# Group-norm mean moved out of the per-chunk path: value weights centred once per head, and PSUM evacuation of the turned attention output shifted from DVE to ACT

A Trainium2 kernel in raw Bass, reviewed for correctness before it was run.

## The reference

~~~python
import numpy as np
import jax
import jax.numpy as jnp
def _softmax(x, axis=-1):
    return jax.nn.softmax(x, axis=axis)
def _gelu(x):
    return jax.nn.gelu(x, approximate=True)
def _silu(x):
    return jax.nn.silu(x)
def _sigmoid(x):
    return jax.nn.sigmoid(x)
def _layernorm(x, axis=-1, eps=1e-05):
    m = jnp.mean(x, axis=axis, keepdims=True)
    v = jnp.var(x, axis=axis, keepdims=True)
    return (x - m) / jnp.sqrt(v + eps)
def _scatter_add(tgt, idx, src, axis=0):
    return tgt.at[idx].add(src)
def _segment_sum(src, seg, n):
    return jax.ops.segment_sum(src, seg, n)
kernel_name = 'mk_macaron_d1_jaxref_r8_2306fb'
def setup_inputs(seed: int=0):
    np.random.seed(seed)
    _w = jnp.asarray
    def _L0_attn_setup():
        import jax, jax.numpy as jnp
        import numpy as np
        NHEADS = 16
        SCALE_BASE = 512.0
        EPS = 1e-05
        def _rotate_every_two(x):
            x1 = x[..., ::2]
            x2 = x[..., 1::2]
            return jnp.stack([-x2, x1], axis=-1).reshape(x.shape)
        def _xpos(x, offset=0):
            B, T, C = x.shape
            dim_scale = (jnp.arange(0, C, 2, dtype=jnp.float32) + 0.4 * C) / (1.4 * C)
            pos = jnp.arange(offset, offset + T, dtype=jnp.float32)
            scale = dim_scale[None, :] ** (pos[:, None] / SCALE_BASE)
            inv_freq = 1.0 / 10000.0 ** (jnp.arange(0, C, 2, dtype=jnp.float32) / C)
            sinusoid = pos[:, None] * inv_freq[None, :]
            sin = jnp.repeat(jnp.sin(sinusoid) * scale, 2, axis=-1)
            cos = jnp.repeat(jnp.cos(sinusoid) * scale, 2, axis=-1)
            return x * cos[None] + _rotate_every_two(x) * sin[None]
        def _decay_mask(H, T, dtype):
            gamma = 1.0 - 2.0 ** (-5.0 - jnp.arange(H, dtype=jnp.float32))
            idx = jnp.arange(T)
            diff = idx[:, None] - idx[None, :]
            exp = jnp.where(diff >= 0, diff, 0).astype(jnp.float32)
            mask = jnp.where(diff[None] >= 0, gamma[:, None, None] ** exp[None], 0.0)
            return (mask.astype(dtype), gamma)
        key = jax.random.key(seed)
        ks = jax.random.split(key, 4)
        B, T, C = (4, 128, 256)
        s = 0.02
        return {'x': jax.random.normal(ks[0], (B, T, C), dtype=jnp.float32), 'w_qkv': jax.random.normal(ks[1], (C, 3 * C), dtype=jnp.float32) * s, 'w_g': jax.random.normal(ks[2], (C, C), dtype=jnp.float32) * s, 'w_proj': jax.random.normal(ks[3], (C, C), dtype=jnp.float32) * s, 'gn_weight': jnp.ones((C,), dtype=jnp.float32), 'gn_bias': jnp.zeros((C,), dtype=jnp.float32)}
    _L0_attn_in = _L0_attn_setup()
    def _L0_ffn_setup():
        import jax, jax.numpy as jnp
        import numpy as np
        B, S, H, I = (1, 64, 256, 768)
        def _quantized_matmul(x, w, scale):
            wq = w.astype(jnp.float8_e4m3fn).astype(x.dtype)
            y = jnp.einsum('bsi,io->bso', x, wq)
            return y * scale
        key = jax.random.key(seed)
        ks = jax.random.split(key, 7)
        return {'x': jax.random.normal(ks[0], (B, S, H), dtype=jnp.float32), 'gate_w': jax.random.normal(ks[1], (H, I), dtype=jnp.float32) * 0.02, 'up_w': jax.random.normal(ks[2], (H, I), dtype=jnp.float32) * 0.02, 'down_w': jax.random.normal(ks[3], (I, H), dtype=jnp.float32) * 0.02, 'gate_scale': jax.random.uniform(ks[4], (I,), dtype=jnp.float32, minval=0.5, maxval=1.5), 'up_scale': jax.random.uniform(ks[5], (I,), dtype=jnp.float32, minval=0.5, maxval=1.5), 'down_scale': jax.random.uniform(ks[6], (H,), dtype=jnp.float32, minval=0.5, maxval=1.5)}
    _L0_ffn_in = _L0_ffn_setup()
    _d = {'L0_attn_x': _L0_attn_in['x'], 'L0_attn_w_qkv': _L0_attn_in['w_qkv'], 'L0_attn_w_g': _L0_attn_in['w_g'], 'L0_attn_w_proj': _L0_attn_in['w_proj'], 'L0_attn_gn_weight': _L0_attn_in['gn_weight'], 'L0_attn_gn_bias': _L0_attn_in['gn_bias'], 'L0_ffn_gate_w': _L0_ffn_in['gate_w'], 'L0_ffn_up_w': _L0_ffn_in['up_w'], 'L0_ffn_down_w': _L0_ffn_in['down_w'], 'L0_ffn_gate_scale': _L0_ffn_in['gate_scale'], 'L0_ffn_up_scale': _L0_ffn_in['up_scale'], 'L0_ffn_down_scale': _L0_ffn_in['down_scale']}
    _x0 = _d['L0_attn_x']
    _d['L0_attn_x'] = jax.random.normal(jax.random.fold_in(jax.random.key(seed), 1), (1, 1024, 256), dtype=_x0.dtype)
    del _x0
    return _d
def reference(L0_attn_x, L0_attn_w_qkv, L0_attn_w_g, L0_attn_w_proj, L0_attn_gn_weight, L0_attn_gn_bias, L0_ffn_gate_w, L0_ffn_up_w, L0_ffn_down_w, L0_ffn_gate_scale, L0_ffn_up_scale, L0_ffn_down_scale):
    def _L0_attn_ref(x, w_qkv, w_g, w_proj, gn_weight, gn_bias):
        import jax, jax.numpy as jnp
        import numpy as np
        NHEADS = 16
        SCALE_BASE = 512.0
        EPS = 1e-05
        def _rotate_every_two(x):
            x1 = x[..., ::2]
            x2 = x[..., 1::2]
            return jnp.stack([-x2, x1], axis=-1).reshape(x.shape)
        def _xpos(x, offset=0):
            B, T, C = x.shape
            dim_scale = (jnp.arange(0, C, 2, dtype=jnp.float32) + 0.4 * C) / (1.4 * C)
            pos = jnp.arange(offset, offset + T, dtype=jnp.float32)
            scale = dim_scale[None, :] ** (pos[:, None] / SCALE_BASE)
            inv_freq = 1.0 / 10000.0 ** (jnp.arange(0, C, 2, dtype=jnp.float32) / C)
            sinusoid = pos[:, None] * inv_freq[None, :]
            sin = jnp.repeat(jnp.sin(sinusoid) * scale, 2, axis=-1)
            cos = jnp.repeat(jnp.cos(sinusoid) * scale, 2, axis=-1)
            return x * cos[None] + _rotate_every_two(x) * sin[None]
        def _decay_mask(H, T, dtype):
            gamma = 1.0 - 2.0 ** (-5.0 - jnp.arange(H, dtype=jnp.float32))
            idx = jnp.arange(T)
            diff = idx[:, None] - idx[None, :]
            exp = jnp.where(diff >= 0, diff, 0).astype(jnp.float32)
            mask = jnp.where(diff[None] >= 0, gamma[:, None, None] ** exp[None], 0.0)
            return (mask.astype(dtype), gamma)
        B, T, C = x.shape
        H = NHEADS
        D = C // H
        qkv = x @ w_qkv
        q, k, v = jnp.split(qkv, 3, axis=-1)
        q = _xpos(q, offset=0)
        k = _xpos(k, offset=0)
        q = q.reshape(B, T, H, D).transpose(0, 2, 1, 3)
        k = k.reshape(B, T, H, D).transpose(0, 2, 1, 3)
        v = v.reshape(B, T, H, D).transpose(0, 2, 1, 3)
        mask, _ = _decay_mask(H, T, x.dtype)
        scores = jnp.einsum('bhtd,bhsd->bhts', q, k) * D ** (-0.5)
        scores = scores * mask[None]
        y = jnp.einsum('bhts,bhsd->bhtd', scores, v)
        yg = y.transpose(0, 2, 1, 3).reshape(B * T, H, D)
        mu = jnp.mean(yg, axis=-1, keepdims=True)
        var = jnp.var(yg, axis=-1, keepdims=True)
        yn = (yg - mu) / jnp.sqrt(var + EPS)
        yn = yn.reshape(B * T, C) * gn_weight[None] + gn_bias[None]
        yn = yn.reshape(B, T, C)
        out = jax.nn.silu(x @ w_g) * yn
        return out @ w_proj
    def _L0_ffn_ref(x, gate_w, up_w, down_w, gate_scale, up_scale, down_scale):
        import jax, jax.numpy as jnp
        import numpy as np
        B, S, H, I = (1, 64, 256, 768)
        def _quantized_matmul(x, w, scale):
            wq = w.astype(jnp.float8_e4m3fn).astype(x.dtype)
            y = jnp.einsum('bsi,io->bso', x, wq)
            return y * scale
        gate = jax.nn.silu(_quantized_matmul(x, gate_w, gate_scale))
        up = _quantized_matmul(x, up_w, up_scale)
        fuse = gate * up
        return _quantized_matmul(fuse, down_w, down_scale)
    x = L0_attn_x
    x = x + 0.5 * _L0_ffn_ref(_layernorm(x, axis=-1), L0_ffn_gate_w, L0_ffn_up_w, L0_ffn_down_w, L0_ffn_gate_scale, L0_ffn_up_scale, L0_ffn_down_scale)
    x = x + _L0_attn_ref(_layernorm(x, axis=-1), L0_attn_w_qkv, L0_attn_w_g, L0_attn_w_proj, L0_attn_gn_weight, L0_attn_gn_bias)
    x = x + 0.5 * _L0_ffn_ref(_layernorm(x, axis=-1), L0_ffn_gate_w, L0_ffn_up_w, L0_ffn_down_w, L0_ffn_gate_scale, L0_ffn_up_scale, L0_ffn_down_scale)
    return x
_drawn_inputs = setup_inputs
def setup_inputs(seed=0):
    import zlib
    import numpy as np
    out = dict(_drawn_inputs(seed))
    spreads = {'L0_attn_gn_weight': (1.0, 0.6), 'L0_attn_gn_bias': (0.0, 0.8)}
    factors = {'L0_ffn_gate_scale': 5.296, 'L0_ffn_up_scale': 6.146, 'L0_ffn_down_scale': 5.964}
    for name, (base, spread) in spreads.items():
        noise = np.random.default_rng([zlib.crc32(name.encode()), seed]).standard_normal(out[name].shape)
        drawn = base * np.exp(spread * noise) if base else spread * noise
        out[name] = jnp.asarray(drawn.astype(out[name].dtype))
    for name, factor in factors.items():
        out[name] = (out[name] * factor).astype(out[name].dtype)
    return out
~~~

## The kernel before

This version passed the check below.

Parts that the change does not touch are left out, as marked.

~~~python
from contextlib import ExitStack
import numpy as np
import concourse.bass as bass
from concourse import mybir
F32, F32R, F16, U32 = mybir.dt.float32, mybir.dt.float32r, mybir.dt.float16, mybir.dt.uint32
ALU = mybir.AluOpType
ACT = mybir.ActivationFunctionType
AX = mybir.AxisListType
P = 128
T, C, I = 1024, 256, 768
H, D = 16, 16
NT = T // P
KC = C // P
NI = I // P
TH = 4
GT = TH * P
NG = NT // TH
HG = 4
EPS = 1e-5
EXP_BITS, HALF_BIT = 0x7F800000, 0x00400000
LIFT = 2.0 ** 20
GRID_MIN = 1.5 * 2.0 ** -6
W_SCALE = 1.125 * 2.0 ** 119
H_SCALE = 2.0 ** -90
F_SCALE = 2.0 ** -60
GRID_SLOTS = 3
X_ROOTS = 3
NORM_ON_ACT = [0, 1, 2, 3, 4, 5, 6, 7]
CUTS = [0, 128, 384, 768]
PIECES = [(m, a, b) for a, b in zip(CUTS, CUTS[1:]) for m in ("gate", "up")] + [("down", 0, 3), ("down", 3, 6)]
SUB_ON_POOL = [0, 1, 2, 4, 5, 6, 7]
# ... lines 32 to 34 left out
PRODUCTS = ([(g, i) for g in range(NG) for i in range(3)] + [(g, i) for g in range(NG) for i in range(3, NI)]
            + [(g, i) for g in range(NG, 2 * NG) for i in range(NI)])
PIECES_NEEDED = [2, 4, 4, 6, 6, 6]
REST_ON_POOL = [3, 4, 9, 10]
FUSE_SLOTS = 4
SG_SLOTS = 4
WARM_UP = 3
# ... lines 42 to 69 left out
def macaron(nc, x, w_qkv, w_g, w_proj, gn_w, gn_b, gate_w, up_w, down_w, gate_s, up_s, down_s,
            rotation_t, mask_t, out):
    with ExitStack() as ctx:
        def sb(name, shape, dt=F32):
            return ctx.enter_context(nc.sbuf_tensor(name, shape, dt))
        def sem(name):
            return ctx.enter_context(nc.semaphore(name))
# ... lines 77 to 81 left out
        wr = {m: sb(f"{m}_r", [P, KC * I], F32R) for m in ("gate", "up", "down")}
        wqkv = sb("wqkv", [P, KC, 3 * C])
        wg = sb("wg", [P, KC, C])
        wp = sb("wp", [P, KC, C])
# ... lines 86 to 95 left out
        h = sb("h", [P, TH, C])
        hh = sb("hh", [P, 2, KC, NG, GT], F32R)
        minus = sb("minus", [P, P], F32R)
        gact = sb("gact", [P, 2, GT])
        fuse = sb("fuse", [P, FUSE_SLOTS, GT])
        fhi = sb("fhi", [P, NG, NI, GT], F32R)
        flo = sb("flo", [P, NG, NI, GT], F32R)
        yd = sb("yd", [P, 2, C])
        h2 = sb("h2", [P, 2, KC, P])
        rc = sb("rc", [P, 2 * C])
        rs = sb("rs", [P, 2 * C])
        rot = sb("rot", [P, 2, 2 * C])
        qT = sb("qT", [P, 2, KC, P])
        qM = sb("qM", [P, KC, 2, P])
        kT = sb("kT", [P, KC, P])
        v2 = sb("v2", [P, 2, H, 2 * D])
        sc = sb("sc", [P, HG, KC, 2, P])
        kvm = sb("kvm", [P, KC, P])
        state = sb("state", [P, 2, KC, P])
        yT = sb("yT", [P, 2, KC, P])
        gsum = sb("gsum", [P, H])
        gd = sb("gd", [P, 2, C])
        gsq = sb("gsq", [P, C])
        gvar = sb("gvar", [P, H])
        gve = sb("gve", [P, H])
        grstd = sb("grstd", [P, 2, H])
        gn = sb("gn", [P, C])
        sg = sb("sg", [P, SG_SLOTS, KC, P])
        ga = sb("ga", [P, KC, P])
        go = sb("go", [P, KC, P])
        hhi, hlo = hh[:, 0], hh[:, 1]
        raws = {m: raw[:, i * KC * I:(i + 1) * KC * I] for i, m in enumerate(("gate", "up", "down"))}
        rotation = raw[:, 0:NT * 2 * C].rearrange("p (t c) -> p t c", t=NT)
        early = 2 * KC * I // (2 * C)
        ident, causal, own = msk[:, 0:P], msk[:, P:2 * P], msk[:, 2 * P:3 * P]
        gate_col, up_col = vec[:, 0:NI], vec[:, NI:2 * NI]
        gnw_col, gnb_col = vec[:, 2 * NI:2 * NI + KC], vec[:, 2 * NI + KC:2 * NI + 2 * KC]
        v_own = [v2[:, b].rearrange("p (a e) w -> p a (e w)", e=2).rearrange("p a (u w) -> p a u w", w=D)[:, :, 0::3]
                 for b in range(2)]
        def piece(base, q):
            m, a, b = PIECES[q]
# ... lines 137 to 143 left out
        bank = [ctx.enter_context(nc.psum_tensor(f"bank{i}", [P, 512], F32)) for i in range(8)]
# ... lines 145 to 149 left out
        b_qkT, b_turn = b_sc[0], b_sc[1]
        b_turned_y = [bank[7]] * (NT - 1) + [bank[5]]
        b_gn = [bank[7]] * (NT - 2) + [bank[6], bank[0]]
        x_in = [sem(f"x_in{n}") for n in range(3)]
        ident_in, mask_in, rows_in, ds_in = sem("ident_in"), sem("mask_in"), sem("rows_in"), sem("ds_in")
        raw_in = [sem(f"raw_in{q}") for q in range(len(PIECES))]
        wqkv_in, wg_in, wp_in, early_in, late_in, stored = (
            sem(n) for n in ("wqkv_in", "wg_in", "wp_in", "early_in", "late_in", "stored"))
        exp_done, clip_done, added, sub_dve, sub_pool, w_ready = (
            sem(n) for n in ("exp_done", "clip_done", "added", "sub_dve", "sub_pool", "w_ready"))
        shift_done, h_act, minus_done, high_taken = (sem(n) for n in ("shift_done", "h_act", "minus_done", "high_taken"))
        vec_turned, vec_done, ds_done, const_done, v_zero = (
            sem(n) for n in ("vec_turned", "vec_done", "ds_done", "const_done", "v_zero"))
        stats_done, aggr_done, ve_done, rstd_done, h_done, turned = (
            sem(n) for n in ("stats_done", "aggr_done", "ve_done", "rstd_done", "h_done", "turned"))
        hhi_done, hlo_done, gate_done, up_done, silu_done, fuse_done, fhi_done, flo_dve = (
            sem(n) for n in ("hhi_done", "hlo_done", "gate_done", "up_done", "silu_done", "fuse_done",
                             "fhi_done", "flo_dve"))
        flo_pool = sem("flo_pool")
        down_done, yd_done, x1_done, out_done = (sem(n) for n in ("down_done", "yd_done", "x1_done", "out_done"))
        h2_done, qk_done, rc_done, rs_done, rot_done, vg_done, v_done, sg_done = (
            sem(n) for n in ("h2_done", "qk_done", "rc_done", "rs_done", "rot_done", "vg_done", "v_done", "sg_done"))
        qk_turned, qk_copied, qT_copied = (sem(n) for n in ("qk_turned", "qk_copied", "qT_copied"))
        sc_done, sc_masked, y_done, kv_done, kvm_done, state_done = (
            sem(n) for n in ("sc_done", "sc_masked", "y_done", "kv_done", "kvm_done", "state_done"))
        yT_done, y_turned, gsum_done, gd_done, gsq_done, gvar_done, gve_done, grstd_done, gn_done = (
            sem(n) for n in ("yT_done", "y_turned", "gsum_done", "gd_done", "gsq_done", "gvar_done", "gve_done",
                             "grstd_done", "gn_done"))
        gn_turned, ga_done, go_done, proj_done, x2_done = (
            sem(n) for n in ("gn_turned", "ga_done", "go_done", "proj_done", "x2_done"))
        root_groups = ([(0, 2), (2, TH), (TH, NT)] + [(n, n + 1) for n in range(NT, 2 * NT)]
                       + [(2 * NT, 2 * NT + TH - 1), (2 * NT + TH - 1, 2 * NT + TH), (2 * NT + TH, 3 * NT - 2),
                          (3 * NT - 2, 3 * NT)])
        def roots_until(n):
            return next(i for i, (a, b) in enumerate(root_groups) if a <= n < b) + 1
        block = ctx.enter_context(nc.Block())
        @block.sync
        def _(sp):
            x_dram = x.rearrange("b (g t p) c -> (b g) p t c", g=NG, p=P)
            out_dram = out.rearrange("b (t p) c -> (b t) p c", p=P)
            w_dram = {"gate": gate_w.rearrange("(k p) n -> p k n", p=P), "up": up_w.rearrange("(k p) n -> p k n", p=P),
                      "down": down_w.rearrange("(k p) n -> p k n", p=P)}
            def load_piece(q):
                m, a, b = PIECES[q]
                src = w_dram[m][:, a:b, :] if m == "down" else w_dram[m][:, :, a:b]
                sp.dma_start(piece(raws[m], q), src).then_inc(raw_in[q], 16)
            sp.dma_start(xt[:, 0:2, :], x_dram[0][:, 0:2, :]).then_inc(x_in[0], 16)
# ... lines 197 to 205 left out
            sp.dma_start(ds[:, :], down_s.partition_broadcast(P)).then_inc(ds_in, 16)
            sp.dma_start(wqkv[:, :, :], w_qkv.rearrange("(k p) n -> p k n", p=P)).then_inc(wqkv_in, 16)
            sp.dma_start(wg[:, :, :], w_g.rearrange("(k p) n -> p k n", p=P)).then_inc(wg_in, 16)
            sp.dma_start(wp[:, :, :], w_proj.rearrange("(k p) n -> p k n", p=P)).then_inc(wp_in, 16)
# ... lines 210 to 221 left out
        def _(pool):
# ... lines 223 to 226 left out
            def roots(i):
                a, b = root_groups[i]
                pool.wait_ge(aggr_done, b)
                pool.tensor_scalar(ve[:, a:b], mv[:, a:b, 1], EPS, None, ALU.add).then_inc(ve_done, 1)
                pool.wait_ge(ve_done, i + 1)
                pool.tensor_tensor(rstd[:, a:b], ve[:, a:b], neg_half[:, 0:b - a], ALU.pow).then_inc(rstd_done, 1)
# ... lines 233 to 237 left out
            def add_down(t):
                pool.wait_ge(yd_done, t + 1)
                pool.tensor_tensor(x1[:, t, :], yd[:, t % 2, :], xt[:, t, :], ALU.add).then_inc(x1_done, 1)
            def group_roots(c):
                pool.wait_ge(gvar_done, c + 1)
                if c >= 1:
                    pool.wait_ge(grstd_done, c)
                pool.tensor_scalar(gve[:, :], gvar[:, :], 1.0 / D, EPS, ALU.mult, ALU.add).then_inc(gve_done, 1)
                pool.wait_ge(gve_done, c + 1)
                if c >= 2:
                    pool.wait_ge(gn_done, c - 1)
                pool.tensor_tensor(grstd[:, c % 2], gve[:, :], neg_half[:, :], ALU.pow).then_inc(grstd_done, 1)
            def add_state(c):
                pool.wait_ge(kvm_done, c + 1)
                if c >= 2:
                    pool.wait_ge(state_done, c - 1)
                    pool.wait_ge(gn_done, c - 1)
                pool.wait_ge(y_done, c)
                pool.tensor_tensor(state[:, (c + 1) % 2], state[:, c % 2], kvm[:, :, :], ALU.add).then_inc(state_done, 1)
            pool.memset(neg_half[:, :], -0.5).then_inc(const_done, 1)
            pool.memset(v2[:, :, :, :], 0.0).then_inc(v_zero, 1)
# ... lines 259 to 303 left out
        def _(act):
            def to_weights(q):
                if q in SUB_ON_POOL:
                    act.wait_ge(sub_pool, subs(q + 1)[1])
                else:
                    act.wait_ge(sub_dve, subs(q + 1)[0])
                nc.scalar.activation(piece(wr[PIECES[q][0]][:, :], q), packed(grid, q), ACT.Copy,
                                     scale=W_SCALE).then_inc(w_ready, 1)
            def norm_act(n):
# ... lines 313 to 317 left out
            def negative_ident():
                act.wait_ge(ident_in, 16)
                nc.scalar.activation(minus[:, :], ident, ACT.Copy, scale=-1.0 / H_SCALE).then_inc(minus_done, 1)
            def low_h(g, k):
                act.wait_ge(high_taken, KC * (g // NG) + k + 1)
                if g >= NG:
                    act.wait_ge(up_done, NG * NI)
                nc.scalar.activation(hlo[:, k, g % NG, :], turn[g][k][:, :], ACT.Copy, scale=H_SCALE).then_inc(hlo_done, 1)
            def turned_vectors():
                act.wait_ge(vec_turned, 1)
                nc.scalar.activation(vec[:, 0:NI], bank[7][:, 0:NI], ACT.Copy, scale=1.0 / (W_SCALE * H_SCALE))
                nc.scalar.activation(vec[:, NI:2 * NI], bank[7][:, NI:2 * NI], ACT.Copy,
                                     scale=F_SCALE / (W_SCALE * H_SCALE))
                nc.scalar.activation(vec[:, 2 * NI:], bank[7][:, 2 * NI:2 * NI + 2 * KC], ACT.Copy).then_inc(vec_done, 1)
            def half_scale():
                act.wait_ge(ds_in, 16)
                nc.scalar.activation(ds[:, :], ds[:, :], ACT.Copy, scale=0.5 / (W_SCALE * F_SCALE)).then_inc(ds_done, 1)
            def split_h(g, k):
                act.wait_ge(turned, (g if g < NG else g + NG) * TH + TH)
                if g >= NG:
                    act.wait_ge(up_done, NG * NI)
                nc.scalar.activation(hhi[:, k, g % NG, :], turn[g][k][:, :], ACT.Copy, scale=H_SCALE).then_inc(hhi_done, 1)
            def silu(j):
                if j == 0:
# ... lines 342 to 348 left out
            def split_f(j):
# ... lines 350 to 352 left out
                g, i = PRODUCTS[j]
                nc.scalar.activation(fhi[:, g % NG, i, :], fuse[:, j % FUSE_SLOTS, :], ACT.Copy).then_inc(fhi_done, 1)
            def copy_h2(c):
                act.wait_ge(turned, NT + c + 1)
# ... lines 357 to 359 left out
                nc.scalar.activation(h2[:, c % 2, :, :], b_turn[:, 0:C].rearrange("p (k t) -> p k t", k=KC),
                                     ACT.Copy).then_inc(h2_done, 1)
            def copy_v(c):
                act.wait_ge(vg_done, c + 1)
# ... lines 364 to 368 left out
                nc.scalar.activation(v_own[c % 2], b_vg[:, 0:C].rearrange("p (a e w) -> p a e w", e=2, w=D),
                                     ACT.Copy).then_inc(v_done, 1)
                if c >= SG_SLOTS:
                    act.wait_ge(go_done, c - SG_SLOTS + 1)
                nc.scalar.activation(sg[:, c % SG_SLOTS, :, :], b_vg[:, C:2 * C].rearrange("p (k t) -> p k t", k=KC),
                                     ACT.Silu).then_inc(sg_done, 1)
            def copy_qk(c):
                act.wait_ge(qk_turned, c + 1)
                if c == 0:
                    act.wait_ge(mask_in, 16)
                if c >= 1:
                    act.wait_ge(sc_done, c)
                q_src, k_src = (b_qkT[:, a:a + C].rearrange("p (k t) -> p k t", k=KC) for a in (0, C))
                nc.scalar.activation(kT[:, :, :], k_src, ACT.Copy)
                for m in range(2):
                    last = nc.scalar.activation(qM[:, :, m, :], q_src, ACT.Copy, scale=msk[:, 3 * P + m:3 * P + m + 1])
                last.then_inc(qk_copied, 1)
                if c >= 2:
                    act.wait_ge(y_done, c - 1)
                nc.scalar.activation(qT[:, c % 2], q_src, ACT.Copy).then_inc(qT_copied, 1)
            def copy_y(c):
                act.wait_ge(y_done, c + 1)
                if c >= 2:
                    act.wait_ge(y_turned, c - 1)
                nc.scalar.activation(yT[:, c % 2, :, :], b_y.rearrange("p (k t) -> p k t", k=KC),
                                     ACT.Copy).then_inc(yT_done, 1)
            def square(c):
                act.wait_ge(gd_done, c + 1)
                if c >= 1:
                    act.wait_ge(gvar_done, c)
                nc.scalar.activation(gsq[:, :], gd[:, c % 2], ACT.Square).then_inc(gsq_done, 1)
            def affine(c):
                act.wait_ge(gn_turned, c + 1)
                if c >= 1:
                    act.wait_ge(go_done, c)
                for k in range(KC):
                    last = nc.scalar.activation(ga[:, k, :], b_gn[c][:, C + k * P:C + (k + 1) * P], ACT.Identity,
                                                scale=gnw_col[:, k:k + 1], bias=gnb_col[:, k:k + 1])
                last.then_inc(ga_done, 1)
            act.dma_start(ident, mask_t[:, 0:P]).then_inc(ident_in, 16)
            for src, at, n in ((gate_s, 0, NI), (up_s, NI, NI), (gn_w, 2 * NI, KC), (gn_b, 2 * NI + KC, KC)):
                act.dma_start(rows[at:at + n, :], src.rearrange("(i p) -> i p", p=P)).then_inc(rows_in, 16)
            act.wait_ge(const_done, 1)
            nc.scalar.activation(warm[:, :], neg_half[:, 0:1], ACT.Silu)
            norm_act(0)
            norm_act(1)
            turned_vectors()
            negative_ident()
            norm_act(2)
            norm_act(3)
            to_weights(0)
# ... lines 420 to 451 left out
            split_f(6)
            silu(9)
            split_f(7)
            silu(10)
            split_f(8)
            to_weights(7)
            split_f(9)
            split_f(10)
            silu(11)
            split_f(11)
            copy_h2(0)
            copy_v(0)
            copy_h2(1)
            copy_qk(0)
            copy_h2(2)
            copy_qk(1)
            copy_v(1)
            copy_y(0)
            copy_h2(3)
            copy_qk(2)
            copy_y(1)
            copy_v(2)
            for c in range(2, 5):
                square(c - 2)
                copy_h2(c + 2)
                copy_v(c + 1)
                affine(c - 2)
                copy_qk(c + 1)
                copy_y(c)
            square(3)
            copy_h2(7)
            copy_v(6)
            affine(3)
            copy_qk(6)
            square(4)
            copy_y(5)
            copy_qk(7)
            affine(4)
            copy_v(7)
            copy_y(6)
            c, j0 = NT - 1, NG * NI
            square(c - 2)
            split_h(2, 0)
            split_h(2, 1)
            low_h(2, 0)
            low_h(2, 1)
            square(c - 1)
            copy_y(c)
            square(c)
            silu(j0)
            affine(c - 2)
            silu(j0 + 1)
            affine(c - 1)
            silu(j0 + 2)
            split_f(j0)
            affine(c)
            silu(j0 + 3)
            split_f(j0 + 1)
            split_f(j0 + 2)
            silu(j0 + 4)
            split_h(3, 0)
            split_h(3, 1)
            silu(j0 + 5)
            split_f(j0 + 3)
            silu(j0 + 6)
            split_f(j0 + 4)
            split_f(j0 + 5)
            silu(j0 + 7)
            silu(j0 + 8)
# ... lines 521 to 530 left out
        def _(dve):
# ... lines 532 to 537 left out
            def grid_clip(q):
                dve.wait_ge(exp_done, q + 1)
                dve.tensor_scalar(packed(grid, q), packed(grid, q), GRID_MIN, LIFT, ALU.max, ALU.mult).then_inc(clip_done, 1)
            def grid_add(q):
                dve.wait_ge(clip_done, q + 1)
                w = piece(raws[PIECES[q][0]], q)
                dve.tensor_tensor(w, w, packed(grid, q), ALU.add).then_inc(added, 1)
            def subtract(q):
                dve.wait_ge(added, q + 1)
                dve.tensor_tensor(packed(grid, q), piece(raws[PIECES[q][0]], q), packed(grid, q),
                                  ALU.subtract).then_inc(sub_dve, 1)
            def shift_rows(g):
                a, b = root_groups[g]
                dve.wait_ge(rstd_done, g + 1)
                dve.scalar_tensor_tensor(out=shift[:, a:b], in0=mv[:, a:b, 0], scalar=-1.0, in1=rstd[:, a:b],
                                         op0=ALU.mult, op1=ALU.mult).then_inc(shift_done, 1)
            def tile_stats(n):
                if n < NT:
# ... lines 556 to 570 left out
            def norm_tile(n):
# ... lines 572 to 575 left out
                dve.tensor_scalar(h[:, n % TH, :], src[:, n % NT, :], mv[:, n, 0:1], rstd[:, n:n + 1],
                                  ALU.subtract, ALU.mult).then_inc(h_done, 1)
            def norm(a, b):
                for n in range(a, b):
                    norm_tile(n)
            def rest_h(g, k):
# ... lines 582 to 584 left out
                dve.scalar_tensor_tensor(out=hlo[:, k, g % NG, :], in0=turn[g][k][:, :], scalar=H_SCALE,
                                         in1=hhi[:, k, g % NG, :].bitcast(F32), op0=ALU.mult,
                                         op1=ALU.subtract).then_inc(hlo_done, 1)
            def fuse_up(j):
                dve.wait_ge(up_done, j + 1)
                dve.wait_ge(silu_done, j + 1)
                if j == 0:
                    dve.wait_ge(vec_done, 1)
                last = j - FUSE_SLOTS
                if last >= 0:
                    if last in REST_ON_POOL:
                        dve.wait_ge(flo_pool, rests(last + 1)[1])
                    else:
                        dve.wait_ge(flo_dve, rests(last + 1)[0])
                i = PRODUCTS[j][1]
                dve.scalar_tensor_tensor(out=fuse[:, j % FUSE_SLOTS, :], in0=pairs[j // (NG * NI)][j % 2][1][:, :], scalar=up_col[:, i:i + 1],
                                         in1=gact[:, j % 2, :], op0=ALU.mult, op1=ALU.mult).then_inc(fuse_done, 1)
            def rest_f(j):
                dve.wait_ge(fhi_done, j + 1)
# ... lines 604 to 608 left out
            def scale_down(d):
# ... lines 610 to 614 left out
                if d >= NT + 2:
                    dve.wait_ge(out_done, d - NT - 1)
                dve.tensor_tensor(yd[:, d % 2, :], downs[d][:, 0:C], ds[:, :], ALU.mult).then_inc(yd_done, 1)
            def add_down(d):
                dve.wait_ge(yd_done, d + 1)
                dve.tensor_tensor(xt[:, d - NT, :], yd[:, d % 2, :], x1[:, d - NT, :], ALU.add).then_inc(out_done, 1)
            def rotate_parts(c):
                dve.wait_ge(qk_done, c + 1)
# ... lines 623 to 629 left out
                for a, dst, done in ((0, rc, rc_done), (C, rs, rs_done)):
                    dve.tensor_tensor(dst[:, :].rearrange("p (i e) -> p i e", e=2), src,
                                      rotation[:, c, a:a + C].unsqueeze(2).to_broadcast([P, C, 2]), ALU.mult).then_inc(done, 1)
            def rotate(c):
                dve.wait_ge(rc_done, c + 1)
# ... lines 635 to 640 left out
                dve.tensor_tensor(ro[:, :, 0], rc2[:, :, 0], rs2[:, :, 1], ALU.subtract).then_inc(rot_done, 1)
                dve.tensor_tensor(ro[:, :, 1], rc2[:, :, 1], rs2[:, :, 0], ALU.add).then_inc(rot_done, 1)
            def mask_scores(c, r):
                dve.wait_ge(sc_done, c + 1)
                if c >= 1:
                    dve.wait_ge(y_done, c)
                dve.tensor_tensor(sc[:, r].rearrange("p k m t -> p (k m) t"),
                                  b_sc[r][:, :].rearrange("p (g t) -> p g t", t=P),
                                  causal.unsqueeze(1).to_broadcast([P, 2 * KC, P]), ALU.mult).then_inc(sc_masked, 1)
            def mask_kv(c):
                if c == 0:
                    dve.wait_ge(mask_in, 16)
                dve.wait_ge(kv_done, c + 1)
                if c >= 2:
                    dve.wait_ge(state_done, c - 1)
                dst = kvm[:, :, :] if c else state[:, 1]
                dve.tensor_tensor(dst, b_kv.rearrange("p (k d) -> p k d", k=KC),
                                  own.unsqueeze(1).to_broadcast([P, KC, P]), ALU.mult).then_inc(kvm_done, 1)
            def per_head(t):
                return t.rearrange("p (h d) -> p h d", h=H)
            def group_mean(c):
                dve.wait_ge(y_turned, c + 1)
                if c >= 1:
                    dve.wait_ge(gd_done, c)
                dve.tensor_reduce(gsum[:, :], per_head(b_turned_y[c][:, 0:C]), AX.X, ALU.add).then_inc(gsum_done, 1)
                dve.wait_ge(gsum_done, c + 1)
                if c >= 2:
                    dve.wait_ge(gn_done, c - 1)
                dve.scalar_tensor_tensor(out=per_head(gd[:, c % 2]), in0=gsum[:, :].unsqueeze(2).to_broadcast([P, H, D]),
                                         scalar=-1.0 / D, in1=per_head(b_turned_y[c][:, 0:C]),
                                         op0=ALU.mult, op1=ALU.add).then_inc(gd_done, 1)
            def group_var(c):
                dve.wait_ge(gsq_done, c + 1)
                if c >= 1:
                    dve.wait_ge(gve_done, c)
                dve.tensor_reduce(gvar[:, :], per_head(gsq[:, :]), AX.X, ALU.add).then_inc(gvar_done, 1)
            def group_norm(c):
                dve.wait_ge(grstd_done, c + 1)
                if c >= 1:
                    dve.wait_ge(gn_turned, c)
                dve.tensor_tensor(per_head(gn[:, :]), per_head(gd[:, c % 2]),
                                  grstd[:, c % 2].unsqueeze(2).to_broadcast([P, H, D]), ALU.mult).then_inc(gn_done, 1)
            def gated(c):
                dve.wait_ge(ga_done, c + 1)
                dve.wait_ge(sg_done, c + 1)
                if c >= 1:
                    dve.wait_ge(proj_done, c)
                dve.tensor_tensor(go[:, :, :], ga[:, :, :], sg[:, c % SG_SLOTS, :, :], ALU.mult).then_inc(go_done, 1)
            def add_proj(c):
                dve.wait_ge(proj_done, c + 1)
                dve.tensor_tensor(x1[:, c, :], b_gn[c][:, C:2 * C], x1[:, c, :], ALU.add).then_inc(x2_done, 1)
            tile_stats(0)
            tile_stats(1)
            mean_var(0)
            mean_var(1)
            tile_stats(2)
            tile_stats(3)
            mean_var(2)
            grid_step(0)
# ... lines 700 to 749 left out
            fuse_up(8)
            fuse_up(9)
            rest_f(6)
            rest_f(7)
            rest_f(8)
            fuse_up(10)
            scale_down(0)
            scale_down(1)
            tile_stats(NT)
            mean_var(NT)
            tile_stats(NT + 1)
            mean_var(NT + 1)
            norm_tile(NT)
            scale_down(2)
            fuse_up(11)
            scale_down(3)
            norm_tile(NT + 1)
            rest_f(11)
            tile_stats(NT + 2)
            mean_var(NT + 2)
            rotate_parts(0)
            scale_down(4)
            tile_stats(11)
            rotate(0)
            norm_tile(NT + 2)
            mean_var(11)
            norm_tile(11)
            scale_down(5)
            scale_down(6)
            rotate_parts(1)
            mask_scores(0, 0)
            mask_scores(0, 1)
            rotate(1)
            mask_scores(0, 2)
            mask_scores(0, 3)
            mask_kv(0)
            rotate_parts(2)
            rotate(2)
            mask_scores(1, 0)
            mask_scores(1, 1)
            scale_down(7)
            mask_scores(1, 2)
            mask_kv(1)
            group_mean(0)
            mask_scores(1, 3)
            tile_stats(12)
            mean_var(12)
            norm_tile(12)
            for c in range(2, 5):
                group_var(c - 2)
                rotate_parts(c + 1)
                mask_scores(c, 0)
                mask_scores(c, 1)
                rotate(c + 1)
                if c >= 3:
                    add_proj(c - 3)
                group_norm(c - 2)
                mask_kv(c)
                mask_scores(c, 2)
                mask_scores(c, 3)
                norm_stats(NT + c + 3, NT + c + 4)
                gated(c - 2)
                group_mean(c - 1)
                norm_tile(NT + c + 3)
            rotate_parts(6)
            group_var(3)
            mask_scores(5, 0)
            mask_scores(5, 1)
            tile_stats(16)
            mask_kv(5)
            rotate(6)
            mask_scores(5, 2)
            add_proj(2)
            group_norm(3)
            mask_scores(5, 3)
            tile_stats(17)
            rotate_parts(7)
            mean_var(16)
            group_mean(4)
            mean_var(17)
            tile_stats(18)
            gated(3)
            group_var(4)
            rotate(7)
            mask_scores(6, 0)
            mean_var(18)
            mask_scores(6, 1)
            mask_scores(6, 2)
            add_proj(3)
            mask_kv(6)
            group_norm(4)
            mask_scores(6, 3)
            tile_stats(19)
            norm_tile(16)
            mean_var(19)
            norm_tile(17)
            gated(4)
            norm_tile(18)
            group_mean(5)
            norm_tile(19)
            c, j0 = NT - 1, NG * NI
            mask_scores(c, 0)
            group_var(c - 2)
            mask_scores(c, 1)
            mask_scores(c, 2)
            mask_scores(c, 3)
            group_mean(c - 1)
            group_var(c - 1)
            add_proj(c - 3)
            group_norm(c - 2)
            group_mean(c)
            group_var(c)
            tile_stats(2 * NT + 4)
            group_norm(c - 1)
            mean_var(2 * NT + 4)
            gated(c - 2)
            fuse_up(j0)
            gated(c - 1)
            add_proj(c - 2)
            group_norm(c)
            fuse_up(j0 + 1)
            tile_stats(2 * NT + 5)
            rest_f(j0)
            mean_var(2 * NT + 5)
            gated(c)
            add_proj(c - 1)
            fuse_up(j0 + 2)
            tile_stats(2 * NT + 6)
            add_proj(c)
            tile_stats(2 * NT + 7)
            mean_var(2 * NT + 6)
# ... lines 881 to 924 left out
        def _(pe):
# ... lines 926 to 928 left out
            def turn_h(g):
# ... lines 930 to 935 left out
                if g == 3:
                    pe.wait_ge(gd_done, NT)
                    pe.wait_ge(x2_done, NT - 1)
                for t in range(TH):
# ... lines 940 to 968 left out
            def gate_up(j, parts=("gate", "up")):
# ... lines 970 to 976 left out
                for m in parts:
# ... lines 978 to 988 left out
                    mm.then_inc(gate_done if m == "gate" else up_done, 1)
            def down(d, first=0, last=NI):
                g, t = divmod(d, TH)
                n = products_until(g, last - 1)
                pe.wait_ge(flo_dve, rests(n)[0])
                pe.wait_ge(flo_pool, rests(n)[1])
                if d == 0:
                    pe.wait_ge(w_ready, len(PIECES) - 1 if last <= NI // 2 else len(PIECES))
                if first == 0:
                    if d == 1:
# ... lines 999 to 1001 left out
                    elif d == NT:
                        pe.wait_ge(gd_done, NT - 1)
                        pe.wait_ge(x2_done, NT - 2)
                    elif d == NT + 1:
                        pe.wait_ge(x2_done, NT)
                    elif d >= NT + 6:
                        pe.wait_ge(hlo_done, 2 * NG * KC)
                for i in range(first, last):
                    for half in (fhi, flo):
                        mm = pe.matmul(downs[d][:, 0:C], half[:, g % NG, i, t * P:(t + 1) * P],
                                       wr["down"][:, i * C:(i + 1) * C],
                                       start=(i == 0 and half is fhi), stop=(i == NI - 1 and half is flo))
                if last == NI:
                    mm.then_inc(down_done, 1)
            def turn_h2(c):
# ... lines 1017 to 1020 left out
                    pe.wait_ge(h2_done, 1)
                else:
                    pe.wait_ge(sc_masked, HG * (c - 2) + 2)
                for k in range(KC):
                    mm = pe.transpose(b_turn[:, k * P:(k + 1) * P], h[:, (NT + c) % TH, k * P:(k + 1) * P], ident)
                mm.then_inc(turned, 1)
            def project_qk(c):
                pe.wait_ge(h2_done, c + 1)
                if c == 0:
                    pe.wait_ge(wqkv_in, 16)
                    pe.wait_ge(hlo_done, KC * NG)
                else:
                    pe.wait_ge(rc_done, c)
                    pe.wait_ge(rs_done, c)
                for k in range(KC):
                    mm = pe.matmul(b_qk[:, :], h2[:, c % 2, k, :], wqkv[:, k, 0:2 * C], start=(k == 0), stop=(k == KC - 1))
                mm.then_inc(qk_done, 1)
            def project_vg(c):
                pe.wait_ge(h2_done, c + 1)
                if c == 0:
                    pe.wait_ge(wqkv_in, 16)
                    pe.wait_ge(wg_in, 16)
                    pe.wait_ge(silu_done, NG * NI)
                else:
                    pe.wait_ge(sg_done, c)
                for k in range(KC):
                    pe.matmul(b_vg[:, 0:C], h2[:, c % 2, k, :], wqkv[:, k, 2 * C:3 * C], start=(k == 0), stop=(k == KC - 1))
                for m in range(KC):
                    for k in range(KC):
                        mm = pe.matmul(b_vg[:, C + m * P:C + (m + 1) * P], wg[:, k, m * P:(m + 1) * P],
                                       h2[:, c % 2, k, :], start=(k == 0), stop=(k == KC - 1))
                mm.then_inc(vg_done, 1)
            def turn_qk(c):
                pe.wait_ge(rot_done, 2 * (c + 1))
                if c == 0:
                    pe.wait_ge(fuse_done, NG * NI)
                else:
                    pe.wait_ge(sc_masked, HG * (c - 1) + 1)
                for a in range(2 * KC):
                    mm = pe.transpose(b_qkT[:, a * P:(a + 1) * P], rot[:, c % 2, a * P:(a + 1) * P], ident)
                mm.then_inc(qk_turned, 1)
# ... lines 1062 to 1076 left out
            def values(c):
# ... lines 1078 to 1080 left out
                if c >= 1:
                    pe.wait_ge(yT_done, c)
                    pe.wait_ge(qT_copied, c + 1)
                if c >= 2:
# ... lines 1085 to 1098 left out
            def update_state(c):
# ... lines 1100 to 1103 left out
                else:
                    pe.wait_ge(yT_done, c)
                    pe.wait_ge(kvm_done, c)
                for k in range(KC):
# ... lines 1108 to 1110 left out
            def turn_y(c):
                pe.wait_ge(yT_done, c + 1)
                if c == 0:
                    pe.wait_ge(yd_done, NT)
                elif c == NT - 1:
                    pe.wait_ge(sc_masked, HG * NT)
                elif c == NT - 2:
                    pe.wait_ge(gd_done, c)
                    pe.wait_ge(ga_done, c - 1)
                    pe.wait_ge(x2_done, c - 2)
# ... lines 1121 to 1124 left out
                for k in range(KC):
                    mm = pe.transpose(b_turned_y[c][:, k * P:(k + 1) * P], yT[:, c % 2, k, :], ident)
                mm.then_inc(y_turned, 1)
            def turn_gn(c):
                pe.wait_ge(gn_done, c + 1)
                if c == NT - 1:
                    pe.wait_ge(yT_done, NT)
                elif c == NT - 2:
                    pe.wait_ge(sc_masked, HG * NT)
                elif c >= 1:
                    pe.wait_ge(x2_done, c)
                pe.wait_ge(gd_done, NT - 1 if c >= NT - 3 else c + 1)
                for k in range(KC):
                    mm = pe.transpose(b_gn[c][:, C + k * P:C + (k + 1) * P], gn[:, k * P:(k + 1) * P], ident)
                mm.then_inc(gn_turned, 1)
            def project_out(c):
                pe.wait_ge(go_done, c + 1)
                if c == 0:
                    pe.wait_ge(wp_in, 16)
                pe.wait_ge(gd_done, NT - 1 if c >= NT - 4 else c + 2)
                pe.wait_ge(ga_done, c + 1)
                for k in range(KC):
# ... lines 1147 to 1296 left out
_INS = ["L0_attn_x", "L0_attn_w_qkv", "L0_attn_w_g", "L0_attn_w_proj", "L0_attn_gn_weight", "L0_attn_gn_bias",
        "L0_ffn_gate_w", "L0_ffn_up_w", "L0_ffn_down_w", "L0_ffn_gate_scale", "L0_ffn_up_scale", "L0_ffn_down_scale"]
def kernel(**inputs):
# ... lines 1300 to 1305 left out
    for name, a in given.items():
        arrays[f"in_{name}"] = a
        args.append(nc.dram_tensor(f"in_{name}", a.shape, mybir.dt.from_np(a.dtype), kind="ExternalInput").ap())
    out = nc.dram_tensor("out", (1, T, C), F32, kind="ExternalOutput").ap()
# ... lines 1310 to 1313 left out
~~~

## The change

The per-head mean of the attention output is linear in the value weights. Subtracting each head's mean from the value columns of `wqkv` once makes every `y` zero-mean by construction. `center_values` does this on DVE before the first value projection, and the eight per-chunk `group_mean` calls disappear. ACT's `take_y` squares the turned output for the variance and copies it into `gd`, which relieves DVE in the attention phase.

~~~diff
--- before.py
+++ after.py
@@ -112,9 +112,9 @@
         sc = sb("sc", [P, HG, KC, 2, P])
         kvm = sb("kvm", [P, KC, P])
         state = sb("state", [P, 2, KC, P])
         yT = sb("yT", [P, 2, KC, P])
-        gsum = sb("gsum", [P, H])
+        wsum = sb("wsum", [P, KC, H])
         gd = sb("gd", [P, 2, C])
         gsq = sb("gsq", [P, C])
         gvar = sb("gvar", [P, H])
         gve = sb("gve", [P, H])
@@ -171,10 +171,10 @@
             sem(n) for n in ("h2_done", "qk_done", "rc_done", "rs_done", "rot_done", "vg_done", "v_done", "sg_done"))
         qk_turned, qk_copied, qT_copied = (sem(n) for n in ("qk_turned", "qk_copied", "qT_copied"))
         sc_done, sc_masked, y_done, kv_done, kvm_done, state_done = (
             sem(n) for n in ("sc_done", "sc_masked", "y_done", "kv_done", "kvm_done", "state_done"))
-        yT_done, y_turned, gsum_done, gd_done, gsq_done, gvar_done, gve_done, grstd_done, gn_done = (
-            sem(n) for n in ("yT_done", "y_turned", "gsum_done", "gd_done", "gsq_done", "gvar_done", "gve_done",
+        yT_done, y_turned, wsum_done, wv_done, gd_done, gsq_done, gvar_done, gve_done, grstd_done, gn_done = (
+            sem(n) for n in ("yT_done", "y_turned", "wsum_done", "wv_done", "gd_done", "gsq_done", "gvar_done", "gve_done",
                              "grstd_done", "gn_done"))
         gn_turned, ga_done, go_done, proj_done, x2_done = (
             sem(n) for n in ("gn_turned", "ga_done", "go_done", "proj_done", "x2_done"))
         root_groups = ([(0, 2), (2, TH), (TH, NT)] + [(n, n + 1) for n in range(NT, 2 * NT)]
@@ -391,13 +391,16 @@
                 if c >= 2:
                     act.wait_ge(y_turned, c - 1)
                 nc.scalar.activation(yT[:, c % 2, :, :], b_y.rearrange("p (k t) -> p k t", k=KC),
                                      ACT.Copy).then_inc(yT_done, 1)
-            def square(c):
-                act.wait_ge(gd_done, c + 1)
+            def take_y(c):
+                act.wait_ge(y_turned, c + 1)
                 if c >= 1:
                     act.wait_ge(gvar_done, c)
-                nc.scalar.activation(gsq[:, :], gd[:, c % 2], ACT.Square).then_inc(gsq_done, 1)
+                nc.scalar.activation(gsq[:, :], b_turned_y[c][:, 0:C], ACT.Square).then_inc(gsq_done, 1)
+                if c >= 2:
+                    act.wait_ge(gn_done, c - 1)
+                nc.scalar.activation(gd[:, c % 2], b_turned_y[c][:, 0:C], ACT.Copy).then_inc(gd_done, 1)
             def affine(c):
                 act.wait_ge(gn_turned, c + 1)
                 if c >= 1:
                     act.wait_ge(go_done, c)
@@ -468,37 +471,37 @@
             copy_v(1)
             copy_y(0)
             copy_h2(3)
             copy_qk(2)
+            take_y(0)
             copy_y(1)
             copy_v(2)
             for c in range(2, 5):
-                square(c - 2)
                 copy_h2(c + 2)
                 copy_v(c + 1)
                 affine(c - 2)
                 copy_qk(c + 1)
+                take_y(c - 1)
                 copy_y(c)
-            square(3)
             copy_h2(7)
             copy_v(6)
             affine(3)
             copy_qk(6)
-            square(4)
+            take_y(4)
             copy_y(5)
             copy_qk(7)
             affine(4)
             copy_v(7)
             copy_y(6)
             c, j0 = NT - 1, NG * NI
-            square(c - 2)
+            take_y(c - 2)
             split_h(2, 0)
             split_h(2, 1)
             low_h(2, 0)
             low_h(2, 1)
-            square(c - 1)
+            take_y(c - 1)
             copy_y(c)
-            square(c)
+            take_y(c)
             silu(j0)
             affine(c - 2)
             silu(j0 + 1)
             affine(c - 1)
@@ -657,26 +660,25 @@
                 dve.tensor_tensor(dst, b_kv.rearrange("p (k d) -> p k d", k=KC),
                                   own.unsqueeze(1).to_broadcast([P, KC, P]), ALU.mult).then_inc(kvm_done, 1)
             def per_head(t):
                 return t.rearrange("p (h d) -> p h d", h=H)
-            def group_mean(c):
-                dve.wait_ge(y_turned, c + 1)
-                if c >= 1:
-                    dve.wait_ge(gd_done, c)
-                dve.tensor_reduce(gsum[:, :], per_head(b_turned_y[c][:, 0:C]), AX.X, ALU.add).then_inc(gsum_done, 1)
-                dve.wait_ge(gsum_done, c + 1)
-                if c >= 2:
-                    dve.wait_ge(gn_done, c - 1)
-                dve.scalar_tensor_tensor(out=per_head(gd[:, c % 2]), in0=gsum[:, :].unsqueeze(2).to_broadcast([P, H, D]),
-                                         scalar=-1.0 / D, in1=per_head(b_turned_y[c][:, 0:C]),
-                                         op0=ALU.mult, op1=ALU.add).then_inc(gd_done, 1)
+            def center_values():
+                wv = wqkv[:, :, 2 * C:3 * C].rearrange("p k (h d) -> p k h d", h=H)
+                dve.wait_ge(wqkv_in, 16)
+                dve.tensor_reduce(wsum[:, :, :], wv, AX.X, ALU.add).then_inc(wsum_done, 1)
+                dve.wait_ge(wsum_done, 1)
+                for k in range(KC):
+                    last = dve.scalar_tensor_tensor(out=wv[:, k], in0=wsum[:, k].unsqueeze(2).to_broadcast([P, H, D]),
+                                                    scalar=-1.0 / D, in1=wv[:, k], op0=ALU.mult, op1=ALU.add)
+                last.then_inc(wv_done, 1)
             def group_var(c):
                 dve.wait_ge(gsq_done, c + 1)
                 if c >= 1:
                     dve.wait_ge(gve_done, c)
                 dve.tensor_reduce(gvar[:, :], per_head(gsq[:, :]), AX.X, ALU.add).then_inc(gvar_done, 1)
             def group_norm(c):
                 dve.wait_ge(grstd_done, c + 1)
+                dve.wait_ge(gd_done, c + 1)
                 if c >= 1:
                     dve.wait_ge(gn_turned, c)
                 dve.tensor_tensor(per_head(gn[:, :]), per_head(gd[:, c % 2]),
                                   grstd[:, c % 2].unsqueeze(2).to_broadcast([P, H, D]), ALU.mult).then_inc(gn_done, 1)
@@ -766,8 +768,9 @@
             norm_tile(NT + 1)
             rest_f(11)
             tile_stats(NT + 2)
             mean_var(NT + 2)
+            center_values()
             rotate_parts(0)
             scale_down(4)
             tile_stats(11)
             rotate(0)
@@ -789,9 +792,8 @@
             mask_scores(1, 1)
             scale_down(7)
             mask_scores(1, 2)
             mask_kv(1)
-            group_mean(0)
             mask_scores(1, 3)
             tile_stats(12)
             mean_var(12)
             norm_tile(12)
@@ -808,9 +810,8 @@
                 mask_scores(c, 2)
                 mask_scores(c, 3)
                 norm_stats(NT + c + 3, NT + c + 4)
                 gated(c - 2)
-                group_mean(c - 1)
                 norm_tile(NT + c + 3)
             rotate_parts(6)
             group_var(3)
             mask_scores(5, 0)
@@ -824,9 +825,8 @@
             mask_scores(5, 3)
             tile_stats(17)
             rotate_parts(7)
             mean_var(16)
-            group_mean(4)
             mean_var(17)
             tile_stats(18)
             gated(3)
             group_var(4)
@@ -844,21 +844,18 @@
             mean_var(19)
             norm_tile(17)
             gated(4)
             norm_tile(18)
-            group_mean(5)
             norm_tile(19)
             c, j0 = NT - 1, NG * NI
             mask_scores(c, 0)
             group_var(c - 2)
             mask_scores(c, 1)
             mask_scores(c, 2)
             mask_scores(c, 3)
-            group_mean(c - 1)
             group_var(c - 1)
             add_proj(c - 3)
             group_norm(c - 2)
-            group_mean(c)
             group_var(c)
             tile_stats(2 * NT + 4)
             group_norm(c - 1)
             mean_var(2 * NT + 4)
@@ -1037,9 +1034,9 @@
                 mm.then_inc(qk_done, 1)
             def project_vg(c):
                 pe.wait_ge(h2_done, c + 1)
                 if c == 0:
-                    pe.wait_ge(wqkv_in, 16)
+                    pe.wait_ge(wv_done, 1)
                     pe.wait_ge(wg_in, 16)
                     pe.wait_ge(silu_done, NG * NI)
                 else:
                     pe.wait_ge(sg_done, c)
~~~

## The check

The check is the build for the chip, then a run in the instruction-level simulator with its race detector on. The run must end, and the outputs must be finite and agree with the reference within bounds. The ways it can end:

A. it passes
B. a data race: two accesses to the same memory (SBUF, PSUM or DRAM) that nothing orders, a PSUM bank conflict among them
C. a semaphore race: a wait that different increments can meet, or an increment or clear that is not ordered with a wait and can change what the wait sees
D. deadlock or hang: instructions wait on each other for ever, whether the build finds the cycle, the simulator stops, or the run times out
E. NaN or inf turns up in an output or on the way
F. wrong values: finite, but they differ from the reference by more than the check allows
G. a read of memory that was never written or still holds another tile's data, or an access out of bounds
H. the build refuses the kernel: no space, an operand or instruction that the hardware rules do not allow, or a check of the builder such as low-precision accumulation
I. the chip stops the program with an error

## The review, before the run

**Algebra and numerics.** The output `y` is masked scores (and carried state) times `v`, and `v = h2 @ wv`. Subtracting the 16-column mean of each head from `wv` therefore gives exactly `yg - mu`. State, `kvm` and `values` all use the same centred `v`. `group_roots` still scales `gvar` by 1/D and adds EPS. The leftover mean is fp32 rounding.

**`wqkv` in place.**
- DVE waits `wqkv_in`, reduces, waits `wsum_done`, then writes `wv[:, k]` onto itself element by element.
- `project_qk` reads columns 0:2C and the writes touch 2C:3C, so they are disjoint for each k.
- `project_vg(0)` now waits `wv_done`. The increment sits on the second of two in-order DVE instructions, the pattern `affine` and `copy_qk` already use on ACT.

**`gsq` and `gd`.**
- Square waits `gvar_done >= c`, so `group_var(c-1)` has read `gsq`.
- Copy waits `gn_done >= c-1`, so `group_norm(c-2)` has read that `gd` slot.
- `group_norm` gained `dve.wait_ge(gd_done, c + 1)`, and `group_var` waits `gsq_done`.
- Each semaphore rises once per chunk from one engine, 8 in all.

**Bank 7, the riskiest sharing.** Columns 0:C hold turned `y`; columns C:2C hold `gn` and the projection. The reader of 0:C is now ACT, so DVE program order no longer separates it from `add_proj`.
- `take_y(c)`, c = 1..5, follows `affine(c-1)` in ACT order. That follows `turn_gn(c-1)`, which waits `x2_done >= c-1`, so `add_proj(c-2)` is finished.
- `project_out(c-1)` waits `gd_done >= c+1`, so it and `add_proj(c-1)` come after `take_y(c)`.
- `turn_y(6)` waits `gd_done` 6, `ga_done` 5 and `x2_done` 4. `project_out(4)` and `turn_gn(5)` wait `gd_done` 7. The second-pass `down(8)` also waits `gd_done` 7.
- `turn_y(0)` waits `yd_done` 8, so the last first-pass down result has left.
- `gd_done` is raised after both ACT reads, so it still means the bank is free.

**Bank 5, chunk 7.** `turn_y(7)` waits `sc_masked` 32, and `turn_h(3)` waits `gd_done` 8. `take_y(7)` waits `gn_done` 6, so `gd_done` 8 still implies `group_norm(5)` has finished, as the old DVE order did.

**Deadlock.**
- `take_y(4..7)` stand where the old squares stood and need no more than those did.
- `take_y(0)` moved ahead of `copy_y(1)` and `copy_v(2)`. The old DVE ran `group_mean(0)` before `mask_scores(1, 3)`, so PE must run `turn_y(0)` before `values(1)`. No cycle follows.
- `take_y(1..3)` moved ahead of `copy_y(c)`. The PE users of that copy are `turn_y(c)`, which comes after `turn_y(c-1)`, and `update_state(c+1)` and `values(c+1)`, which belong to the next chunk. The old DVE order forces `values(c+1)` after `turn_y(c-1)`. That `update_state(c+1)` also comes later is very likely, but rests on PE lines not shown.
- `take_y(7)` needs `group_norm(5)`, hence `add_proj(4)`, `project_out(4)` and `take_y(6)`, which is earlier on ACT.

**Least trusted place: `project_vg(0)` waiting on `center_values`.** On DVE that call comes after `scale_down(3)` and `rest_f(11)`. A hang would need PE to issue `down(3)` after `project_vg(0)`. The `flo_dve` and `flo_pool` waits of `down(3)` need only the products up to index 8. `project_vg(0)` needs `copy_h2(0)`, which follows `split_f(11)` on ACT. So `down(3)` is ready much earlier and almost certainly precedes it. `copy_v(0)` stalls ACT meanwhile, but nothing DVE needs before `center_values` comes later on ACT.

**Build.** The reduce has three free dimensions into `[P, KC, H]`. The broadcast form is the one the old `gd` step used. All operands are fp32 starting at partition 0. SBUF grows by 64 bytes per partition and one semaphore is added. No shown line still names `gsum`.

Chances: A 0.87, B 0.03, C 0.01, D 0.05, E 0.003, F 0.02, G 0.005, H 0.01, I 0.002.

Forecast: A

## The result

The version passed the check. It also gave the right result on a Trainium2 chip.

## An earlier try

An earlier version of this change failed with a data race:

~~~text
RaceCondition: Single-core race (core 0)
READ(gd) without proper synchronization with prior op WRITE(gd) which is Activation instruction #80, but this READ is only synchronized with Activation instructions through #79.
Prior Instruction I-433 : ACT Activation out=[dt.float32@gd_set:[[512, 128], [1, 256]]] in=[dt.float32@bank7_set:[[512, 128], [1, 256]], 0, 1, 0] func=ActivationFunctionType.Copy  update:S[gd_done]++1
Current Instruction I-987 : DVE TensorTensor wait:S[grstd_done]>=1 out=[dt.float32@gn_set:[[256, 128], [1, 256]]] in=[dt.float32@gd_set:[[512, 128], [1, 256]], dt.float32@grstd_set:[[32, 128], [1, 16], [0, 16]]] op=AluOpType.mult  update:S[gn_done]++1
~~~

From that version to this one:

~~~diff
--- before.py
+++ after.py
@@ -671,18 +671,19 @@
                                                     scalar=-1.0 / D, in1=wv[:, k], op0=ALU.mult, op1=ALU.add)
                 last.then_inc(wv_done, 1)
             def group_var(c):
                 dve.wait_ge(gsq_done, c + 1)
                 if c >= 1:
                     dve.wait_ge(gve_done, c)
                 dve.tensor_reduce(gvar[:, :], per_head(gsq[:, :]), AX.X, ALU.add).then_inc(gvar_done, 1)
             def group_norm(c):
                 dve.wait_ge(grstd_done, c + 1)
+                dve.wait_ge(gd_done, c + 1)
                 if c >= 1:
                     dve.wait_ge(gn_turned, c)
                 dve.tensor_tensor(per_head(gn[:, :]), per_head(gd[:, c % 2]),
                                   grstd[:, c % 2].unsqueeze(2).to_broadcast([P, H, D]), ALU.mult).then_inc(gn_done, 1)
             def gated(c):
                 dve.wait_ge(ga_done, c + 1)
                 dve.wait_ge(sg_done, c + 1)
                 if c >= 1:
                     dve.wait_ge(proj_done, c)
~~~

## Why

**The pair that decides: `gd` between ACT and DVE.** The earlier try differs from this version by one line, `dve.wait_ge(gd_done, c + 1)` in `group_norm`. Without it the race detector stopped at a DVE TensorTensor that reads `gd` and carries only `wait:S[grstd_done]>=1`. That wait is `grstd_done >= c + 1`, so c is 0 and the reader is `group_norm(0)`.

`take_y` issues two ACT instructions. The first writes `gsq` and raises `gsq_done`; the second copies into `gd` and raises `gd_done`. The chain behind `grstd_done` runs from `gsq_done` through `group_var`, `gvar_done` and `group_roots`. It covers the Square only, which fits "only synchronized with Activation instructions through #79" against a Copy at #80.

Before the change the same chain did cover `gd`, because `square` began with `act.wait_ge(gd_done, c + 1)`. When the Square was pointed at PSUM, that link vanished. The new wait restores it.

**Why the Square comes first.** PE reads `gd_done` as "bank free" in `turn_gn`, `project_out` and others. The increment sits on the second of the two ACT reads of the bank, so it still means that. With the Copy first, `gd_done` would rise before the Square had finished reading, and PE could write the bank under it (not run).

**Bank 7 between ACT and DVE.** The reader of columns 0:C is now ACT, while `add_proj` on DVE reads C:2C of the same bank. For c = 1 to 5, `take_y(c)` follows `affine(c-1)` in ACT order. That follows `turn_gn(c-1)`, which from chunk 1 on waits `x2_done`, so `add_proj(c-2)` is over. On the other side, `project_out(c-1)` holds `pe.wait_ge(gd_done, NT - 1 if c >= NT - 4 else c + 2)`, so `add_proj(c-1)` cannot start before `take_y(c)` is done. Chunk 6 is held by `turn_y(6)` waiting `x2_done` 4 and by `project_out(4)` waiting `gd_done` 7. A smaller count in `project_out` could have let the two readers meet (not run).

**Slot reuse.** `gd` has two slots, and the Copy waits `gn_done >= c - 1`, so `group_norm(c-2)` has read its slot. `gsq` has one, and the Square waits `gvar_done >= c`.

**The weights.** `project_vg(0)` waits `wv_done` instead of `wqkv_in`. With the old wait PE could have read columns 2C:3C while DVE rewrote them (not run). Inside `center_values`, `dve.wait_ge(wsum_done, 1)` orders the sums before their use. The algebra holds because, within a head, each column of `y` is the same linear map of the matching column of `v`, and so of the matching weight column, and the outputs agreed with the reference.

**Progress.** `take_y(7)` waits `gn_done` 6 before its Copy. On DVE `group_norm(5)` stands before `group_var(7)`, the first to need that chunk's `gsq`. `group_norm(5)` follows `add_proj(4)`, whose `project_out(4)` needs `take_y(6)`, earlier on ACT. No cycle closes there.

**Not settled.** Much of PE's order is in lines left out, so that `update_state` and `values` do not close a cycle with the moved `take_y` calls rests on the run ending. How far the centred values leave each head's mean from zero is not shown, only that the result is within bounds. No timing is shown, so whether DVE was relieved enough to matter is open.

## On a chip

The Trainium skill, "PSUM — Partial Sum Buffer", says two engines on one bank and quadrant at once collide even at disjoint columns, which is the layout of bank 7 here; the check counts a PSUM bank conflict as a data race, and it reported none. This version also gave the right result on a Trainium2 chip, which is evidence from that run, while the semaphore waits in the code are what should keep it so on later runs.

## The review in hindsight

The forecast was right. What decided it was going through the pairs that the move from DVE to ACT touched: both slot reuses, the bank 7 neighbours through `x2_done` and `gd_done`, and the added wait in `group_norm`. The bank 7 counts hold when worked out again.

One real weakness lies in where the weight fell. The review passes the decisive spot in half a line, "`group_norm` gained `dve.wait_ge(gd_done, c + 1)`", without asking what would happen without it. The earlier try shows that this line is the whole difference between a race and a pass. The code showed the reason: `square` used to wait for `gd_done`, while `take_y` raises `gsq_done` before it writes `gd`, so `grstd_done` no longer implies `gd`.

The review instead named `project_vg(0)` waiting on `center_values` as the place of least trust. That was a fair choice for a hang, since the PE order that would settle it is left out; for `update_state` the review said that its argument rested on such lines.

## What to carry to other kernels

When a consumer is re-pointed at an earlier source, such as PSUM instead of the SBUF copy, the wait it used to make on the copy may disappear, and every later reader that relied only on that wait through a chain of semaphores then loses its ordering. Redraw the chain for each buffer the old path covered and add a direct wait where it no longer reaches. When one engine issues two instructions with two semaphores, a chain from the first says nothing about the second. If a semaphore also means "bank free", keep its increment on the last read of that bank by the engine that raises it, and check readers on other engines separately.
